# A change to a kernel

A Trainium2 kernel in raw Bass. Each change is traced through the code before it is run; then its result is given, and at the end why.

## The inputs

From the reference program:

~~~python
kernel_name = 'mk_flamingo_gated_d2_seqx_r4_f7d096'
~~~

The reference program's inputs, by name, type and shape:

~~~text
x: float32 [1, 2048, 256]
ctx_2048: float32 [1, 1601, 512]
mask_BxS2_if0: int32 [1, 1601]
mask_BxS2_ik0: int32 [1, 1601]
g_xattn: float32 [2]
g_ffn: float32 [2]
L0_xattn_W_in: float32 [256, 256]
L0_xattn_b_in: float32 [256]
L0_xattn_g_res: float32 [256]
L0_xattn_g_init: float32 [512]
L0_ffn_router_w: float32 [256, 8]
L0_ffn_router_b: float32 [8]
L0_ffn_w1: float32 [8, 256, 2048]
L0_ffn_w2: float32 [8, 1024, 256]
L1_xattn_b: float32 [1]
L1_ffn_rw1: float32 [256, 1024]
L1_ffn_rb1: float32 [1024]
L1_ffn_rw2: float32 [1024, 8]
L1_ffn_rb2: float32 [8]
L1_ffn_w1: float32 [8, 256, 1024]
L1_ffn_b1: float32 [8, 1024]
L1_ffn_w2: float32 [8, 1024, 256]
L1_ffn_b2: float32 [8, 256]
~~~

## The kernel

This version passes the check below. Parts that the changes do not touch are left out, as marked.

~~~python
from contextlib import ExitStack
import numpy as np
import concourse.bass as bass
from concourse import mybir
F32 = mybir.dt.float32
F32R = mybir.dt.float32r
I32 = mybir.dt.int32
U32 = mybir.dt.uint32
BF16 = mybir.dt.bfloat16
ALU = mybir.AluOpType
ACT = mybir.ActivationFunctionType
AX = mybir.AxisListType
P = 128
D = 256
T = 2048
NC = T // P
# ... lines 17 to 19 left out
E = 8
FF = 1024
NT0 = T // P + E - 1
NT1 = 2 * T // P + E - 1
EPS = 1e-5
MASKED = -1e30
BEYOND = -3e38
# ... lines 27 to 34 stand in the diff
    a = np.exp(-dt)
    j = np.arange(P)
    gap = (j[None, :] - j[:, None]).astype(np.float64)
    c[:, C_ID:C_ID + P] = np.eye(P)
    c[:, C_L:C_L + P] = np.where(gap >= 0, np.power(a, np.maximum(gap, 0)), 0.0)
    c[:, C_L2:C_L2 + P] = np.power(a, np.minimum(gap + P, 60.0))
    c[:, C_U:C_U + P] = gap > 0
    c[:, C_ONE:C_ONE + P] = 1.0
    seg = np.ones((E, 32), np.float32)
    seg[:, 0] = 0.0
    c[:, C_SEG:C_SEG + E * 32] = seg.reshape(-1)
    c[:, C_SEG16:C_SEG16 + E * 16] = seg[:, :16].reshape(-1)
    c[:, C_IO8:C_IO8 + E] = np.arange(E)
    c[:, C_IOT:C_IOT + 40] = np.arange(40)
    c[:, C_TP:C_TP + NC] = np.arange(NC)[None, :] * P + j[:, None] + 1
    c[REM:, C_PAD] = BEYOND
# ... lines 51 to 56 stand in the diff
        self.sem, self.n = sem, 0
    def step(self, e, made):
        self.n += 1
        made.then_inc(self.sem, 1)
        e.wait_ge(self.sem, self.n)
def build(nc, cst, x, ctx_2048, plen, kmask, g_xattn, g_ffn, W_in, b_in, g_res, g_init, rw0, rb0, w01, w02,
          att_b, rw1, rb1, rw2, rb2, w11, w12, b12, out):
    es = ExitStack()
    with es:
        def sb(name, shape, dt=F32):
            return es.enter_context(nc.sbuf_tensor(name, shape, dt))[:, :]
        def sem(name):
            return es.enter_context(nc.semaphore(name))
        X = sb("X", [P, NC * D]).rearrange("p (c d) -> p c d", d=D)
        WS = [sb(f"WS{i}", [P, 6144]) for i in range(2)]
        KS = sb("KS", [P, E * NK * P], F32R).rearrange("p (h k) -> p h k", h=E)
        V = sb("V", [P, NK * D]).rearrange("p (c d) -> p c d", d=D)
        Z0 = sb("Z0", [P, 4096])
        Z1 = sb("Z1", [P, 4096])
# ... lines 76 to 79 left out
        CT = sb("CT", [P, C_N])
        SM = sb("SM", [P, SMN])
        SI = sb("SI", [P, 168], I32)
        CK = Z1[:, 0:NK * D].rearrange("p (c d) -> p c d", d=D)
        PQ = es.enter_context(nc.psum_tensor("PQ", [P, 2048], F32))[:, :]
        PB = [PQ[:, 512 * i:512 * i + 512] for i in range(4)]
        PB += [es.enter_context(nc.psum_tensor(f"PB{i}", [P, 512], F32))[:, :] for i in range(4, 8)]
        def scratch(name, rows):
            return nc.dram_tensor(name, [rows, D], F32, kind="Internal").ap()
        dep_d, xn0, xn1, yd = (scratch(n, r) for n, r in (
            ("dep_d", NK * P), ("xn0", P + T), ("xn1", P + T), ("yd", P + T)))
        at = [0]
        def sm(n):
            at[0] += n
            assert at[0] <= SMN, at[0]
# ... lines 95 to 101 stand in the diff
        lg, la, OH = sm(NC * E), sm(NC * E), sm(2 * NC * E)
        inc, rk = sm(2 * NC * E), sm(2 * NC * E)
        m1, m2, pr, tt, pos = sm(NC), sm(NC), sm(2 * NC), sm(NC), sm(2 * NC)
        nti, bi, bas, far = sm(E), sm(E), sm(E), sm(E)
        tile, lane, tabp, row = sm(2 * NC), sm(2 * NC), sm(40), sm(2 * NC)
        mxx, sc7 = sm(40), sm(280)
        VW = V.rearrange("p c d -> p (c d)")
# ... lines 109 to 111 left out
        lenf, vv, hi, lo = sm(NK), sm(NK), sm(NK), sm(NK)
        hst, cn, wrp = sm(NC), sm(NC), sm(4)
# ... lines 114 to 126 left out
        FXT = [Z0[:, 512 + 256 * i:768 + 256 * i] for i in range(2)]
        FS = [Z0[:, 1024 + 512 * i:1536 + 512 * i] for i in range(4)]
        FY = [Z0[:, 3072 + 256 * i:3328 + 256 * i] for i in range(2)]
        FB = [Z0[:, 3584 + 256 * i:3840 + 256 * i] for i in range(2)]
        RW1 = Z0[:, 0:2048].rearrange("p (k n) -> p k n", k=2)
        QT = [Z0[:, 2048 + 128 * i:2176 + 128 * i] for i in range(2)]
        REC, OT = Z0[:, 2304:2816], Z0[:, 2816:3328]
        MP = [Z0[:, 3328 + 16 * i:3344 + 16 * i] for i in range(2)]
        MX = Z0[:, 3360:3364]
        RT = Z0[:, 3368:3384]
        GR0 = [WS[1][:, 2048 + 256 * i:2304 + 256 * i] for i in range(NC)]
        PT = [Z1[:, 512 * i:512 * i + 512] for i in range(8)]
# ... lines 139 to 148 stand in the diff
        d_zero = [sem("d_zero0"), sem("d_zero1")]
        d_dep = [sem(f"d_dep{i}") for i in range(2)]
        d_dg = [sem(f"d_dg{i}") for i in range(4)]
        d_xn = [[sem(f"d_xn{l}{i}") for i in range(4)] for l in range(2)]
        d_up = [[sem(f"d_up{l}{i}") for i in range(2)] for l in range(2)]
        d_down = [[sem(f"d_down{l}{i}") for i in range(2)] for l in range(2)]
        d_bias = [sem(f"d_bias{i}") for i in range(2)]
# ... lines 156 to 162 stand in the diff
        v_u, t_dep, v_dep, v_win = sem("v_u"), sem("t_dep"), sem("v_dep"), sem("v_win")
        v_hin, t_hin, a_ht, t_h, v_x1 = sem("v_hin"), sem("t_hin"), sem("a_ht"), sem("t_h"), sem("v_x1")
        v_xn, t_xn, a_xt, t_lg = sem("v_xn"), sem("t_xn"), sem("a_xt"), sem("t_lg")
        v_la, a_ex, v_oh, t_rank, v_slot, t_tab, v_tab, v_eid = (
            [sem(f"{n}{l}") for l in range(2)] for n in ("v_la", "a_ex", "v_oh", "t_rank", "v_slot", "t_tab", "v_tab", "v_eid"))
        v_flag, t_flag, v_mbh, v_ka, t_ka = (sem(n) for n in ("v_flag", "t_flag", "v_mbh", "v_ka", "t_ka"))
        t_tr, a_tr, t_up, t_down, v_y = (
            [sem(f"{n}{l}") for l in range(2)] for n in ("t_tr", "a_tr", "t_up", "t_down", "v_y"))
        a_silu, v_h, a_h = sem("a_silu"), sem("v_h"), sem("a_h")
        v_x2, v_qn, p_q, t_q, a_q, t_pc, v_pc, v_m, t_m, a_m = (
            sem(n) for n in ("v_x2", "v_qn", "p_q", "t_q", "a_q", "t_pc", "v_pc", "v_m", "t_m", "a_m"))
        t_s, a_p, p_acc, t_v, a_ot, a_rec, t_rec, v_rt, t_ot, v_ot, v_x3 = (
            sem(n) for n in ("t_s", "a_p", "p_acc", "t_v", "a_ot", "a_rec", "t_rec", "v_rt", "t_ot", "v_ot", "v_x3"))
        t_xr, v_xr, v_xg, t_hr, a_hr, t_lm, v_lt, t_lt = (
            sem(n) for n in ("t_xr", "v_xr", "v_xg", "t_hr", "a_hr", "t_lm", "v_lt", "t_lt"))
        vc = Chain(sem("v_own"))
        pc = Chain(sem("p_own"))
        def slot_table(l):
            nt, cc = (NT0, NT1)[l], NC * (1 + l)
            lanes = WS[1][:, 4096 - cc * P:4096].rearrange("p (q n) -> p q n", n=P)
            hot = WS[1][:, 4096:4096 + cc * nt].rearrange("p (q t) -> p q t", t=nt)
            vals = (WS[1][:, 4608:4608 + 2 * cc * nt] if l == 0 else VW[:, 0:2 * cc * nt])
            return lanes, hot, vals.rearrange("p (q s t) -> p q s t", s=2, t=nt)
        bank_of = {}
        def landed(i, slots):
            return 16 * (i // slots + 1)
        def val_done(n, kc, hh):
            before = 80 * n + 4 * kc + 4 * max(0, (kc - 1) // 2)
            return before + hh + (5 if kc and kc % 2 == 0 else 1)
        def acc_done(n, kc, hh):
# ... lines 193 to 199 stand in the diff
                if kc == 0:
                    side = maxima(n + 1) if n < 7 else iter(())
                    next(side, None)
                left = (5, 5, 6)[kc % 3] if kc < NK - 1 else 0
                if n < 8:
                    for hh in range(4):
                        scores(n, kc, hh)
                        if kc:
                            next(side, None)
                        if kc in (2, 3) and n:
# ... lines 210 to 225 stand in the diff
            def turned(ring, key, ins, done):
                b = ring["banks"][ring["n"] % len(ring["banks"])]
                ring["n"] += 1
                bank_of[key] = b
                if ring["free"].get(b):
                    e.wait_ge(*ring["free"][b])
                ring["free"][b] = done
                for i, v in enumerate(ins):
                    t = e.transpose(PB[b][:, i * P:i * P + P], v, ident)
                return t
# ... lines 236 to 256 left out
            for c in range(NC + 2):
                if c < NC:
# ... lines 259 to 265 left out
                    e.transpose(PB[4 + c % 2][:, P:2 * P], HIN[c % 4][:, P:2 * P], ident).then_inc(t_hin, 1)
# ... lines 267 to 277 left out
            for c in range(NC + 1):
                if c < NC:
# ... lines 280 to 283 left out
                    e.transpose(PB[4 + c % 2][:, P:2 * P], XN[c % 4][:, P:2 * P], ident).then_inc(t_xn, 1)
# ... lines 285 to 309 left out
            e.matmul(PB[4][0:1, 0:P], flag[:, 0:1], ident, start=True, stop=True).then_inc(t_flag, 1)
            e.wait_ge(v_flag, 2)
            e.matmul(PB[4][:, 0:1], CT[0:1, C_ONE:C_ONE + P], flag[0:1, 1:2], start=True, stop=True).then_inc(t_flag, 1)
            def experts(l, nt, ring, extra):
                up_n = 2 * FF if l == 0 else FF
                def turn_x(i):
                    e.wait_ge(d_xl[l][i % 4], landed(i, 4))
                    turned(ring, ("x", l, i), [FXL[i % 4][:, k * P:k * P + P] for k in range(2)],
                           (a_tr[l], ring["n"] + 1)).then_inc(t_tr[l], 1)
                    bank_of["xt", l, i] = ring["n"]
                def up(c):
                    i, n = divmod(c, 2)
                    w = WS[i % 2][:, 0:2 * up_n].rearrange("p (k n) -> p k n", k=2)
                    if n == 0:
                        e.wait_ge(a_tr[l], bank_of["xt", l, i])
                        e.wait_ge(d_up[l][i % 2], landed(i, 2))
# ... lines 326 to 337 left out
                def down(c):
# ... lines 339 to 342 left out
                    if n == 0:
                        e.wait_ge(d_down[l][i % 2], landed(i, 2))
# ... lines 345 to 370 left out
            ring = {"banks": (4, 5, 3), "n": 0, "free": dict(ring0["free"])}
            def maxima(n):
# ... lines 373 to 386 left out
                for t4 in range(4):
                    e.wait_ge(a_q, 4 * n + t4 + 1)
                    for i in range(16):
# ... lines 390 to 394 left out
                        if ring["free"].get(b):
                            e.wait_ge(*ring["free"][b])
# ... lines 397 to 406 left out
            def scores(n, kc, hh):
# ... lines 408 to 410 left out
                if g >= 3:
                    e.wait_ge(a_p, g - 2)
                e.matmul(PB[g % 3], KS[:, 4 * (n % 2) + hh, kc * P:kc * P + P], QS[n % 2][:, hh, :],
                         start=True, stop=True).then_inc(t_s, 1)
            def summed(n, kc, start, stop, src):
                for hh in range(4):
                    e.matmul(PB[7][32 * hh:32 * hh + 32, :], ones[:, 0:32], src(hh), start=start, stop=stop,
                             tile_position=(0, 32 * hh)).then_inc(t_v, 1)
            def values(n, kc):
                hf = n % 2
                g = 52 * n + 4 * kc
                e.wait_ge(a_p, g + 4)
                if kc == 0 and n:
                    e.wait_ge(a_ot, n)
                for hh in range(4):
                    e.matmul(PB[6][32 * hh:32 * hh + 32, :], V[:, kc, (4 * hf + hh) * 32:(4 * hf + hh) * 32 + 32],
                             PT[(g + hh) % 16], start=kc == 0, stop=kc == NK - 1,
                             tile_position=(0, 32 * hh)).then_inc(t_v, 1)
                if not on_pool(kc):
                    if kc == 2 and n:
                        e.wait_ge(v_rt, n)
                    summed(n, kc, kc == 2, False, lambda hh: PT[(g + hh) % 16])
                if kc == NK - 1:
                    e.wait_ge(p_acc, acc_done(n, NK - 2, 3))
                    summed(n, kc, False, True, lambda hh: ACC[n % 2][:, 512 * hh:512 * hh + 512])
            def turned_out(n):
                e.wait_ge(a_rec, n + 1)
                for j in range(4):
                    t = e.transpose(PB[7][:, j * P:j * P + P], REC[:, j * P:j * P + P], ident)
                t.then_inc(t_rec, 1)
                e.wait_ge(a_ot, n + 1)
# ... lines 442 to 484 stand in the diff
            experts(1, NT1, ring1, lambda c: None)
        @block.vector
        def _(e):
            def stats(c):
                vc.step(e, e.bn_stats(st6[:, 6 * c:6 * c + 6], X[:, c, :]))
                e.bn_aggr(mv[:, 2 * c:2 * c + 2], st6[:, 6 * c:6 * c + 6]).then_inc(vc.sem, 1)
                vc.n += 1
            def inv_std(a=0, b=NC):
                e.wait_ge(vc.sem, vc.n)
                e.tensor_scalar(rst[:, a:b], var[:, a:b], EPS, None, ALU.add).then_inc(v_pw, 1)
# ... lines 495 to 525 left out
            e.scalar_tensor_tensor(cn[:, 15:16], CT[:, C_LAST:C_LAST + 1], wrp[:, 2:3], cn[:, 15:16],
                                   ALU.mult, ALU.add).then_inc(v_cn, 1)
            e.wait_ge(v_cn, 1)
            vc.step(e, e.tensor_scalar(tt, cn, 1.0, float(S2 - 1), ALU.subtract, ALU.min))
# ... lines 530 to 533 left out
            vc.step(e, e.tensor_tensor(rs, ssk, ssv, ALU.add))
            e.tensor_scalar(rs, rs, 1.0 / (2 * D), EPS, ALU.mult, ALU.add).then_inc(v_pw, 1)
            e.wait_ge(p_pw, 1)
            vc.step(e, e.tensor_scalar(rs, rs, float(np.float32(np.exp(-0.001))), None, ALU.mult))
            def evac_dep(c):
                e.wait_ge(t_dep, c + 1)
# ... lines 540 to 546 stand in the diff
                e.scalar_tensor_tensor(U3[c % 3], CK[:, c, :], rs[:, c:c + 1], gIB, ALU.mult, ALU.mult).then_inc(v_u, 1)
                if c >= 1:
                    evac_dep(c - 1)
            evac_dep(NK - 1)
            e.wait_ge(d_x, 64)
            for c in range(NC):
                stats(c)
            inv_std()
            e.wait_ge(p_pw, 2)
            vc.step(e, e.tensor_tensor(rst2, rst, rst, ALU.mult))
            vc.step(e, e.tensor_tensor(rst2, rst2, var, ALU.mult))
            e.tensor_scalar(rst2, rst2, EPS, None, ALU.add).then_inc(v_pw, 1)
            e.wait_ge(p_pw, 3)
            vc.step(e, e.tensor_tensor(rst2, rst2, rst, ALU.mult))
            for k in range(2):
                e.tensor_scalar(Win[:, k, :], Win[:, k, :], gres[:, k:k + 1], None, ALU.mult).then_inc(v_win, 1)
            for c in range(NC + 2):
                if c < NC:
                    if c >= 4:
                        e.wait_ge(t_hin, c - 3)
                    e.tensor_scalar(HIN[c % 4], X[:, c, :], mean[:, c:c + 1], rst2[:, c:c + 1], ALU.subtract,
                                    ALU.mult).then_inc(v_hin, 1)
                b = c - 2
                if 0 <= b < NC:
                    e.wait_ge(t_h, b + 1)
                    e.wait_ge(d_dg[b % 4], landed(b, 4))
# ... lines 573 to 579 left out
            def route(l, rb, nt, logits):
# ... lines 581 to 595 left out
                if picks == 1:
                    e.tensor_tensor(a3, l3, m1.unsqueeze(2).broadcast_to([P, NC, E]), ALU.subtract).then_inc(v_la[l], 1)
# ... lines 598 to 600 left out
                else:
                    vc.step(e, e.scalar_tensor_tensor(l3, oh[:, 0:NC, :], -3.0e38, l3, ALU.mult, ALU.add))
                    pick(1, m2)
                    e.tensor_tensor(tt, m2, m1, ALU.subtract).then_inc(v_la[l], 1)
# ... lines 605 to 608 left out
                e.tensor_scalar(pr[:, 0:cc], pr[:, 0:cc], tg[:, 2 + l:3 + l], None, ALU.mult).then_inc(v_oh[l], 1)
# ... lines 610 to 620 left out
                vc.step(e, e.tensor_scalar(bas, bas, float(P), float(7 * P), ALU.mult, ALU.add))
                vc.step(e, e.scalar_tensor_tensor(far, CT[:, C_IO8:C_IO8 + E], float(P), bas, ALU.mult, ALU.subtract))
                r3 = rk[:, 0:n].rearrange("p (e c) -> p e c", e=E)
                i3 = inc[:, 0:n].rearrange("p (e c) -> p e c", e=E)
                vc.step(e, e.scalar_tensor_tensor(i3, r3, float(P), far.unsqueeze(2).broadcast_to([P, E, cc]), ALU.is_lt,
                                                  ALU.mult))
                vc.step(e, e.tensor_tensor(r3, r3, bas.unsqueeze(2).broadcast_to([P, E, cc]), ALU.add))
                vc.step(e, e.tensor_tensor(rk[:, 0:n], rk[:, 0:n], inc[:, 0:n], ALU.add))
                vc.step(e, e.tensor_tensor(rk[:, 0:n], rk[:, 0:n], OH[:, 0:n], ALU.mult))
                vc.step(e, e.tensor_reduce(pos[:, 0:cc], rk[:, 0:n].rearrange("p (e c) -> p c e", e=E), AX.X, ALU.add))
                vc.step(e, e.tensor_copy(posi[:, 0:cc], pos[:, 0:cc]))
                vc.step(e, e.tensor_single_scalar(posi[:, 0:cc], posi[:, 0:cc], 7, ALU.arith_shift_right))
# ... lines 633 to 638 stand in the diff
                    vc.step(e, e.tensor_tensor(row[:, k * NC:(k + 1) * NC], CT[:, C_TP:C_TP + NC],
                                               lane[:, k * NC:(k + 1) * NC], ALU.subtract))
                e.scalar_tensor_tensor(vals[:, :, 0, :], row[:, 0:cc].unsqueeze(2).broadcast_to([P, cc, nt]),
                                       float(P - 1), hot, ALU.add, ALU.mult)
                e.tensor_tensor(vals[:, :, 1, :], hot, pr[:, 0:cc].unsqueeze(2).broadcast_to([P, cc, nt]), ALU.mult)
                for q in range(0, cc, 8):
# ... lines 645 to 648 left out
                vc.step(e, e.tensor_tensor(b7, CT[:, C_IOT:C_IOT + nd].unsqueeze(2).broadcast_to([P, nd, 7]),
# ... lines 650 to 657 left out
            e.wait_ge(p_pw, 4)
            for c in range(NC):
                if c >= 4:
                    e.wait_ge(t_xn, c - 3)
                    e.wait_ge(d_xn[0][c % 4], landed(c - 4, 4))
                e.tensor_scalar(XN[c % 4], X[:, c, :], mean[:, c:c + 1], rst[:, c:c + 1], ALU.subtract,
                                ALU.mult).then_inc(v_xn, 1)
# ... lines 665 to 672 left out
            e.tensor_reduce(flag[:, 0:1], ssk, AX.X, ALU.max).then_inc(v_flag, 1)
            e.wait_ge(t_flag, 1)
            e.tensor_reduce(flag[0:1, 1:2], PB[4][0:1, 0:P], AX.X, ALU.max).then_inc(v_flag, 1)
            e.wait_ge(t_flag, 2)
            e.tensor_scalar(flag[:, 2:3], PB[4][:, 0:1], 32.0 ** -0.5, None, ALU.mult).then_inc(v_flag, 1)
            e.wait_ge(v_flag, 3)
            def experts(l, nt, extra):
                def gated(c):
# ... lines 681 to 683 left out
                    e.tensor_tensor(h, h, PB[2 * (c % 2) + 1], ALU.mult).then_inc(v_h, 1)
                def out_row(i):
                    y = PB[6 + i % 2][:, 0:D]
                    e.wait_ge(t_down[l], 2 * i + 2)
                    if i >= 2:
                        e.wait_ge(d_y[l][i % 2], landed(i - 2, 2))
                    if l == 0:
                        e.tensor_scalar(FY[i % 2], y, tabp[:, i:i + 1], None, ALU.mult).then_inc(v_y[l], 1)
                    else:
                        e.wait_ge(d_bias[i % 2], landed(i, 2))
                        vc.step(e, e.tensor_tensor(FY[i % 2], y, FB[i % 2], ALU.add))
                        e.tensor_scalar(FY[i % 2], FY[i % 2], tabp[:, i:i + 1], None, ALU.mult).then_inc(v_y[l], 1)
# ... lines 696 to 701 left out
            def keys(c):
                if c % 2 == 1 and c // 2 < NK:
# ... lines 704 to 708 left out
                    if k >= 2:
                        e.wait_ge(t_tr[0], bank_of["kt", k - 2, 1])
                    e.tensor_copy(a[:, :, 0:32], k3).then_inc(vc.sem, 1)
# ... lines 712 to 716 left out
                    e.wait_ge(vc.sem, vc.n)
                    e.tensor_tensor(a[:, :, 64:96], k3, a[:, :, 0:32].bitcast(F32), ALU.subtract).then_inc(v_ka, 1)
            experts(0, NT0, keys)
            def added(c):
                e.wait_ge(d_yd[c // 4], 16)
                e.tensor_tensor(X[:, c, :], X[:, c, :], GR0[c], ALU.add).then_inc(v_x2, 1)
                e.wait_ge(v_x2, c + 1)
                stats(c)
            def query_norms(a, b):
                e.tensor_scalar(rst2[:, a:b], rst[:, a:b], flag[:, 2:3], None, ALU.mult).then_inc(v_qn, 1)
            def split(j):
# ... lines 728 to 734 left out
                e.tensor_tensor(au[:, :, 99:100], MX.unsqueeze(2), au[:, :, 97:98].bitcast(F32),
                                ALU.subtract).then_inc(v_m, 1)
            def maxima(n):
# ... lines 738 to 752 left out
            def rest_of_x(piece):
# ... lines 754 to 757 left out
                if piece == 43:
                    e.wait_ge(p_pw, 6)
                    query_norms(4, NC)
            def into_x(n, part):
                qg, hf = divmod(n, 2)
                v = X[:, 4 * qg:4 * qg + 4, hf * P:hf * P + P]
                if part == 0:
                    e.wait_ge(t_rec, n + 1)
                    e.reciprocal(RT, PB[7].rearrange("p (g d) -> p g d", d=32)[:, :, 0]).then_inc(v_rt, 1)
                elif part == 1:
                    e.wait_ge(t_ot, n + 1)
                    e.wait_ge(v_rt, n + 1)
                    e.tensor_tensor(OT.rearrange("p (g d) -> p g d", d=32),
                                    PB[bank_of["o", n]].rearrange("p (g d) -> p g d", d=32),
                                    RT.unsqueeze(2).broadcast_to([P, 16, 32]), ALU.mult).then_inc(v_ot, 1)
                elif part == 2:
                    e.wait_ge(v_ot, n + 1)
                    e.scalar_tensor_tensor(v, OT.rearrange("p (c d) -> p c d", c=4), tg[:, 1:2], v, ALU.mult,
                                           ALU.add).then_inc(v_x3, 1)
                elif part >= 4 and hf:
                    e.wait_ge(v_x3, n + 1)
                    stats(4 * qg + part - 4)
            for c in range(4):
                added(c)
            inv_std(0, 4)
            e.wait_ge(p_pw, 5)
# ... lines 784 to 810 stand in the diff
        @block.scalar
        def _(e):
            e.dma_start(CT, cst).then_inc(d_cst, 16)
            e.dma_start(CK[:, 0:12, :], ctx_2048[0:12 * P, 0:D].rearrange("(c p) d -> p c d", p=P)).then_inc(d_ctx, 16)
            e.wait_ge(v_pad, 2)
            e.dma_start(CK[0:REM, 12, :], ctx_2048[12 * P:S2, 0:D]).then_inc(d_ctx, 16)
# ... lines 817 to 823 stand in the diff
            e.activation(tg, gates, ACT.Tanh).then_inc(a_tg, 1)
            e.wait_ge(d_ctx, 80)
            for c in range(NK):
                e.activation(PB[4][:, 0:D], CK[:, c, :], ACT.Square, accum_out=ssk[:, c:c + 1]).then_inc(a_ss, 1)
                e.activation(PB[5][:, 0:D], V[:, c, :], ACT.Square, accum_out=ssv[:, c:c + 1]).then_inc(a_ss, 1)
                e.wait_ge(a_ss, 2 * c + 2)
            for c in range(NC):
# ... lines 831 to 833 left out
                e.activation(HT[c % 4], PB[4 + c % 2][:, 0:D], ACT.Copy).then_inc(a_ht, 1)
            for c in range(NC):
# ... lines 836 to 838 left out
                e.activation(XT[c % 4], PB[4 + c % 2][:, 0:D], ACT.Copy).then_inc(a_xt, 1)
            e.wait_ge(v_la[0], 1)
            e.activation(la, la, ACT.Exp).then_inc(a_ex[0], 1)
            def experts(l, nt, extra):
                def turn_x(i):
                    e.wait_ge(t_tr[l], bank_of["xt", l, i])
                    if i >= 2:
                        e.wait_ge(t_up[l], (2 - l) * 2 * (i - 1))
                    e.activation(FXT[i % 2], PB[bank_of["x", l, i]][:, 0:D], ACT.Copy).then_inc(a_tr[l], 1)
                def gated(c):
# ... lines 849 to 852 left out
                    if l == 0:
                        e.activation(FS[c % 4], PB[2 * (c % 2)], ACT.Silu).then_inc(a_silu, 1)
                    else:
                        for j in range(4):
                            o = 2 * FF + 4 * n + j
                            t = e.activation(FS[c % 4][:, j * P:j * P + P], PB[c % 4][:, j * P:j * P + P], ACT.Silu,
                                             bias=WS[i % 2][:, o:o + 1])
# ... lines 860 to 867 left out
            def keys(c):
                if c % 2 == 0 and 1 <= c // 2 <= NK:
                    k = c // 2 - 1
                    for f in range(2):
                        e.wait_ge(t_tr[0], bank_of["kt", k, f])
# ... lines 873 to 876 left out
            def maxima(n):
# ... lines 878 to 901 left out
            def scores(n, kc, hh):
                g = 52 * n + 4 * kc + hh
                e.wait_ge(t_s, g + 1)
                if g >= 16:
                    m, rest = divmod(g - 16, 52)
                    k, h = divmod(rest, 4)
                    e.wait_ge(t_v, val_done(m, k, h))
                    if on_pool(k):
                        e.wait_ge(p_acc, acc_done(m, k, h))
                e.activation(PT[g % 16], PB[g % 3], ACT.Exp).then_inc(a_p, 1)
            def attended(n):
                e.wait_ge(t_v, 80 * n + 80)
                if n:
                    e.wait_ge(v_x3, n)
                e.activation(OT, PB[6], ACT.Copy).then_inc(a_ot, 1)
# ... lines 917 to 929 stand in the diff
        @block.gpsimd
        def _(e):
            e.memset(zero, 0.0).then_inc(p_set, 1)
            e.memset(nh, -0.5).then_inc(p_set, 1)
            for t in AK + AU:
                e.memset(t[:, :, 96:128].bitcast(F32), 0.0).then_inc(p_set, 1)
# ... lines 936 to 944 left out
            def power(v, n):
                e.wait_ge(v_pw, n)
                e.tensor_tensor(v, v, nh[:, 0:v.shape[1]], ALU.pow).then_inc(p_pw, 1)
# ... lines 948 to 951 left out
            e.wait_ge(d_dep[0], landed(NK - 1, 2))
            e.wait_ge(d_dep[1], landed(NK - 2, 2))
# ... lines 954 to 959 left out
            def experts(l, nt, xn, into, **add):
                def fetch(i):
                    if i >= 4:
                        e.wait_ge(t_tr[l], bank_of["xt", l, i - 4])
                    e.indirect_dma_start(FXL[i % 4], None, xn, bass.IndirectOffsetOnAxis(
                        ap=tabi[:, i:i + 1].bitcast(U32), axis=0)).then_inc(d_xl[l][i % 4], 16)
                def give(i):
                    e.wait_ge(v_y[l], i + 1)
                    if i:
                        e.wait_ge(d_y[l][(i - 1) % 2], landed(i - 1, 2))
# ... lines 970 to 974 left out
                for i in range(4):
                    e.wait_ge(d_xn[l][i], landed(NC - 1, 4))
# ... lines 977 to 983 left out
            def queries(j):
# ... lines 985 to 990 left out
                if j < 2:
                    e.wait_ge(t_tr[0], bank_of["kt", NK - 1, 1])
# ... lines 993 to 1000 left out
                e.tensor_tensor(a[:, 0:4, 32:64], q3, a[:, 0:4, 0:32].bitcast(F32), ALU.subtract).then_inc(p_q, 1)
            power(rst[:, 0:4], 5)
            for j in range(6):
                queries(j)
            def maxima(n):
                yield
                for t4 in range(4):
                    for i in range(16):
                        if n == 1 and t4 == 2 and i == 5:
                            power(rst[:, 4:NC], 6)
                        if i == (12 if n == 1 and t4 == 2 else 6) and 4 * n + t4 + 2 < 32:
# ... lines 1012 to 1017 stand in the diff
                acc = ACC[n % 2][:, 512 * hh:512 * hh + 512]
                e.wait_ge(a_p, g + 1)
                if kc == 1:
                    if n >= 2:
                        e.wait_ge(t_v, 80 * (n - 1))
                    e.tensor_tensor(acc, PT[(g - 4) % 16], PT[g % 16], ALU.add).then_inc(p_acc, 1)
# ... lines 1024 to 1031 stand in the diff
                e.wait_ge(d_y[1][i], landed(NT1 - 1 - (NT1 - 1 - i) % 2, 2))
        @block.sync
        def _(e):
            e.dma_start(leni, plen).then_inc(d_plen, 16)
            for c in range(0, NC, 4):
                e.dma_start(X[:, c:c + 4, :], x[c * P:(c + 4) * P, :].rearrange("(c p) d -> p c d", p=P)).then_inc(d_x, 16)
            e.dma_start(gIB, g_init[:, 0:D].partition_broadcast(P)).then_inc(d_small, 16)
            e.dma_start(bIB, b_in.partition_broadcast(P)).then_inc(d_small, 16)
            e.dma_start(Win, W_in.rearrange("(k p) n -> p k n", p=P)).then_inc(d_small, 16)
            e.dma_start(gres, g_res).then_inc(d_small, 16)
            e.dma_start(gates[:, 0:2], g_xattn.partition_broadcast(P)).then_inc(d_small, 16)
            e.dma_start(gates[:, 2:4], g_ffn.partition_broadcast(P)).then_inc(d_small, 16)
            e.dma_start(attb, att_b.partition_broadcast(P)).then_inc(d_small, 16)
# ... lines 1045 to 1051 stand in the diff
                e.dma_start(dep_d[c * P:(c + 1) * P, :], DR[c % 2]).then_inc(d_dep[c % 2], 16)
            def experts(l, nt, w_up, w_down, free):
                up_n = 4 * FF if l == 0 else 2 * FF + 8
                regs = {}
                def row(i, n):
                    return bass.ds(regs[i] * n, n) if i >= E else slice(i * n, i * n + n)
                def load_up(i):
# ... lines 1059 to 1066 left out
                    e.dma_start(WS[i % 2][:, 0:up_n], w_up[row(i, P), :]).then_inc(d_up[l][i % 2], 16)
                def load_down(i):
                    if i >= 2:
                        e.wait_ge(t_down[l], 2 * (i - 2) + 2)
                    e.dma_start(WS[i % 2][:, 4096:6144], w_down[row(i, P), :]).then_inc(d_down[l][i % 2], 16)
# ... lines 1072 to 1086 left out
            for c in range(NC):
                e.wait_ge(v_xn, c + 1)
                e.dma_start(xn0[(c + 1) * P:(c + 2) * P, :], XN[c % 4]).then_inc(d_xn[0][c % 4], 16)
            def free0(i):
                if i == 1:
                    e.wait_ge(t_tab[0], 1)
                    e.wait_ge(d_xl[0][0], 16)
                    for k in range(4):
                        e.wait_ge(d_xn[0][k], landed(NC - 1, 4))
            experts(0, NT0, w01, w02, free0)
            for i in range(2):
                e.wait_ge(d_y[0][i], landed(NT0 - 1 - (NT0 - 1 - i) % 2, 2))
            for g in range(4):
                e.dma_start(WS[1][:, 2048 + 1024 * g:3072 + 1024 * g].rearrange("p (c d) -> p c d", d=D),
# ... lines 1101 to 1118 stand in the diff
            e.wait_ge(d_res, 64)
            for i in range(2):
                e.wait_ge(d_y[1][i], landed(NT1 - 1 - (NT1 - 1 - i) % 2, 2))
def kernel(x, ctx_2048, mask_BxS2_if0, mask_BxS2_ik0, g_xattn, g_ffn, L0_xattn_W_in, L0_xattn_b_in, L0_xattn_g_res,
           L0_xattn_g_init, L0_ffn_router_w, L0_ffn_router_b, L0_ffn_w1, L0_ffn_w2, L1_xattn_b, L1_ffn_rw1,
           L1_ffn_rb1, L1_ffn_rw2, L1_ffn_rb2, L1_ffn_w1, L1_ffn_b1, L1_ffn_w2, L1_ffn_b2):
    import concourse.bacc as bacc
    from concourse.bass_utils import run_bass_kernel_spmd
    def arr(a, *shape):
        return np.ascontiguousarray(np.asarray(a).reshape(shape))
# ... lines 1129 to 1136 left out
    ins = {
# ... lines 1138 to 1142 left out
        "g_xattn": arr(g_xattn, 1, 2),
        "g_ffn": arr(g_ffn, 1, 2),
        "W_in": np.ascontiguousarray(np.asarray(L0_xattn_W_in).T),
        "b_in": arr(L0_xattn_b_in, 1, D),
        "g_res": by_partition(L0_xattn_g_res, 2),
        "g_init": arr(L0_xattn_g_init, 1, 2 * D),
        "rw0": arr(L0_ffn_router_w, D, E),
        "rb0": arr(L0_ffn_router_b, 1, E),
        "w01": blocks(L0_ffn_w1, 2),
        "w02": blocks(L0_ffn_w2, 8),
# ... lines 1153 to 1159 stand in the diff
        "w12": blocks(L1_ffn_w2, 8),
        "b12": arr(L1_ffn_b2, E, D),
    }
    nc = bacc.Bacc("TRN2", target_bir_lowering=False, num_devices=1)
    args, arrays = {}, {}
    for name, a in ins.items():
        arrays["in_" + name] = a
        args[name] = nc.dram_tensor("in_" + name, a.shape, mybir.dt.from_np(a.dtype), kind="ExternalInput").ap()
    out = nc.dram_tensor("out_0", (P + T, D), F32, kind="ExternalOutput").ap()
# ... lines 1169 to 1171 left out
~~~

## The check

Each version is built for the chip and then run in the instruction-level simulator with its race detector on. The run must end, and the outputs must be finite and agree with the reference within bounds. A version can fail by a data race, a semaphore race, a deadlock, NaN or inf, wrong values, a read of memory that it has not written, or a refusal by the build. The simulator fills memory that was never written with NaN and refuses most reads of bytes that still belong to an earlier tile.

## Change 1, to the kernel above

~~~diff
--- before.py
+++ after.py
@@ -27,8 +27,9 @@
 C_ID, C_L, C_L2, C_U, C_ONE = 0, 128, 256, 384, 512
 C_SEG, C_IO8, C_IOT, C_TP, C_SEG16 = 640, 896, 904, 944, 960
 C_PAD, C_LAST, C_UI, C_I128 = 1088, 1089, 1090, 1218
-C_N = 1346
-SMN = 3112
+C_SEL = 1346
+C_N = 1354
+SMN = 3048
 def constants():
     c = np.zeros((P, C_N), np.float32)
     dt = -np.log(-np.expm1(-0.001))
@@ -51,6 +52,7 @@
     c[P - 1, C_LAST] = 1.0
     c[:, C_UI:C_UI + P] = gap >= 0
     c[:, C_I128:C_I128 + P] = j[None, :]
+    c[:, C_SEL:C_SEL + E] = j[:, None] % 32 == np.arange(E)[None, :]
     return c
 class Chain:
     def __init__(self, sem):
@@ -95,7 +97,7 @@
             return SM[:, at[0] - n:at[0]]
         ident, ones = CT[:, C_ID:C_ID + P], CT[:, C_ONE:C_ONE + P]
         gates, tg, attb, gres = sm(4), sm(4), sm(1), sm(2)
-        rw0s, rb0s, rb1s, rw2s, rb2s = sm(16), sm(8), sm(8), sm(64), sm(8)
+        rw0s, rb0s, rb1s, rb2s = sm(16), sm(8), sm(8), sm(8)
         ssk, ssv, rs, mb = sm(NK), sm(NK), sm(NK), sm(NK)
         st6, mv, rst, rst2, nh = sm(NC * 6), sm(NC * 2), sm(NC), sm(NC), sm(16)
         flag = sm(4)
@@ -139,10 +141,11 @@
         PT += [WS[0][:, 2048 + 512 * i:2560 + 512 * i] for i in range(8)]
         ACC = [WS[i][:, 0:2048] for i in range(2)]
         PIECE = 402
-        XR = [Z1[:, 256 * i:256 * i + 256] for i in range(4)]
-        XG = [Z1[:, 1024 + 1024 * i:2048 + 1024 * i].rearrange("p (k q) -> p k q", k=2) for i in range(2)]
-        HR = [Z1[:, 3072 + 512 * i:3584 + 512 * i] for i in range(2)]
-        LT = Z0[0:8, 2048:2560]
+        XR = [WS[1][:, 5120 + 256 * i:5376 + 256 * i] for i in range(4)]
+        XG = [WS[1][:, o:o + 1024].rearrange("p (k q) -> p k q", k=2) for o in (2048, 3072, 4096, 0)]
+        HR = [Z1[:, 512 * i:512 * i + 512] for i in range(8)]
+        RW2 = VW[:, 2560:2816].rearrange("p (f e) -> p f e", e=32)
+        LT = Z0[:, 2048:2560]
         mean = mv.rearrange("p (c s) -> p c s", s=2)[:, :, 0]
         var = mv.rearrange("p (c s) -> p c s", s=2)[:, :, 1]
         d_plen, d_x, d_cst, d_ctx, d_small = (sem(n) for n in ("d_plen", "d_x", "d_cst", "d_ctx", "d_small"))
@@ -156,7 +159,7 @@
         d_xl = [[sem(f"d_xl{l}{i}") for i in range(4)] for l in range(2)]
         d_y = [[sem(f"d_y{l}{i}") for i in range(2)] for l in range(2)]
         d_yd = [sem(f"d_yd{g}") for g in range(4)]
-        d_rw1, d_res = sem("d_rw1"), sem("d_res")
+        d_rw1, d_rw2, d_res = sem("d_rw1"), sem("d_rw2"), sem("d_res")
         v_pad, p_set, a_tg = sem("v_pad"), sem("p_set"), sem("a_tg")
         v_len, t_plg, v_loh, v_hst, v_cn, v_plug = (sem(n) for n in ("v_len", "t_plg", "v_loh", "v_hst", "v_cn", "v_plug"))
         a_ss, v_pw, p_pw = sem("a_ss"), sem("v_pw"), sem("p_pw")
@@ -193,7 +196,7 @@
             return 24 * n + 4 * (max(kc, 1) // 2) + hh + 1
         def on_pool(kc):
             return kc == 0 or kc % 2 == 1
-        def interleaved(maxima, scores, values, attended, turned_out, into_x):
+        def interleaved(maxima, scores, values, attended, turned_out, into_x, prepared):
             side = iter(())
             for step in range(8 * NK + 1):
                 n, kc = divmod(step, NK)
@@ -210,16 +213,15 @@
                             into_x(n - 1, 4 * (kc - 2) + hh)
                     for _ in range(left - (4 if kc else 0)):
                         next(side, None)
+                    if n == 7 and kc:
+                        prepared(kc - 1)
                 if step:
                     m, j = divmod(step - 1, NK)
                     values(m, j)
                     if j == NK - 1:
                         attended(m)
-                if kc == 1 and n:
+                if kc == 1 and n and n < 8:
                     turned_out(n - 1)
-            turned_out(7)
-            for part in range(8):
-                into_x(7, part)
         block = es.enter_context(nc.Block())
         @block.tensor
         def _(e):
@@ -442,43 +444,55 @@
                 turned(ring, ("o", n), [OT[:, j * P:j * P + P] for j in range(4)], (v_ot, n + 1)).then_inc(t_ot, 1)
             for _ in maxima(0):
                 pass
-            interleaved(maxima, scores, values, lambda n: None, turned_out, lambda n, part: None)
-            def lm(g, f):
-                m = 8 * g + f
-                e.wait_ge(a_hr, m + 1)
-                if f == 0 and g:
+            def prepared(c):
+                e.wait_ge(v_xr, c + 1)
+                turned(ring, ("xr", c), [XR[c % 4][:, k * P:k * P + P] for k in range(2)],
+                       (v_xg, c + 1)).then_inc(t_xr, 1)
+            interleaved(maxima, scores, values, lambda n: None, turned_out, lambda n, part: None, prepared)
+            def hidden(m):
+                g, f = divmod(m, 8)
+                if f == 0:
+                    e.wait_ge(v_xg, 4 * g + 4)
+                if m == 0:
+                    e.wait_ge(d_rw1, 16)
+                    e.wait_ge(a_p, 416)
+                if m >= 3:
+                    e.wait_ge(a_hr, m - 2)
+                for k in range(2):
+                    t = e.matmul(PB[m % 3], RW1[:, k, f * P:f * P + P], XG[g][:, k, :], start=k == 0, stop=k == 1)
+                t.then_inc(t_hr, 1)
+            def partial_logits(h):
+                g, half = divmod(h, 2)
+                e.wait_ge(a_hr, 4 * h + 4)
+                if h == 0:
+                    e.wait_ge(d_rw2, 16)
+                    e.wait_ge(a_ot, 8)
+                if half == 0 and g:
                     e.wait_ge(v_lt, g)
-                e.matmul(PB[6][0:8, :], rw2s[:, 8 * f:8 * f + 8], HR[m % 2], start=f == 0, stop=f == 7).then_inc(t_lm, 1)
-            for g in range(4):
+                for j in range(4):
+                    t = e.matmul(PB[6][32 * j:32 * j + 32, :], RW2[:, 4 * half + j, :], HR[(4 * h + j) % 8],
+                                 start=half == 0, stop=half == 1, tile_position=(0, 32 * j))
+                t.then_inc(t_lm, 1)
+            def logits_of(g):
+                e.wait_ge(v_lt, g + 1)
+                if g == 0:
+                    e.wait_ge(v_rt, 8)
                 for t4 in range(4):
                     c = 4 * g + t4
-                    e.wait_ge(v_xr, c + 1)
-                    turned(ring, ("xr", c), [XR[c % 4][:, k * P:k * P + P] for k in range(2)],
-                           (v_xg, c + 1)).then_inc(t_xr, 1)
-                for f in range(9):
-                    if f < 8:
-                        m = 8 * g + f
-                        if f == 0:
-                            e.wait_ge(v_xg, 4 * g + 4)
-                        if m == 0:
-                            e.wait_ge(d_rw1, 16)
-                            e.wait_ge(a_p, 416)
-                            e.wait_ge(v_rt, 8)
-                            e.wait_ge(a_ot, 8)
-                        if m >= 3:
-                            e.wait_ge(a_hr, m - 2)
-                        for k in range(2):
-                            t = e.matmul(PB[m % 3], RW1[:, k, f * P:f * P + P], XG[g % 2][:, k, :], start=k == 0,
-                                         stop=k == 1)
-                        t.then_inc(t_hr, 1)
-                    if f >= 1:
-                        lm(g, f - 1)
-                e.wait_ge(v_lt, g + 1)
-                for t4 in range(4):
-                    c = 4 * g + t4
-                    t = e.transpose(PB[7][:, c * E:c * E + E], LT[:, t4 * P:t4 * P + P], ident[0:8, 0:8])
+                    t = e.matmul(PB[7][:, c * E:c * E + E], LT[:, t4 * P:t4 * P + P], CT[:, C_SEL:C_SEL + E], start=True,
+                                 stop=True)
                 t.then_inc(t_lt, 1)
-            e.wait_ge(v_xg, NC)
+            for m in range(32 + 4):
+                if m < 32:
+                    hidden(m)
+                if m == 1:
+                    turned_out(7)
+                if m % 4 == 1 and m > 4:
+                    partial_logits((m - 5) // 4)
+                if m % 8 == 3 and m > 8:
+                    logits_of((m - 11) // 8)
+                if 12 <= m < 16:
+                    prepared(m)
             ranks(1)
             tables(1)
             ring1 = {"banks": (4, 5), "n": 0, "free": {}}
@@ -540,7 +554,7 @@
                 if c >= 2:
                     e.wait_ge(d_dep[c % 2], landed(c - 2, 2))
                 e.tensor_tensor(DR[c % 2], PB[6 + c % 2][:, 0:D], bIB, ALU.add).then_inc(v_dep, 1)
-            e.wait_ge(d_small, 192)
+            e.wait_ge(d_small, 176)
             for c in range(NK):
                 if c >= 3:
                     e.wait_ge(t_dep, c - 1)
@@ -633,6 +647,9 @@
                 vc.step(e, e.tensor_copy(tile[:, 0:cc], posi[:, 0:cc]))
                 vc.step(e, e.scalar_tensor_tensor(lane[:, 0:cc], tile[:, 0:cc], -float(P), pos[:, 0:cc], ALU.mult, ALU.add))
                 lanes, hot, vals = slot_table(l)
+                if l == 1:
+                    for i in range(4):
+                        e.wait_ge(d_xn[1][i], landed(NC - 1, 4))
                 vc.step(e, e.tensor_tensor(hot, CT[:, C_IOT:C_IOT + nt].unsqueeze(1).broadcast_to([P, cc, nt]),
                                            tile[:, 0:cc].unsqueeze(2).broadcast_to([P, cc, nt]), ALU.is_equal))
                 for k in range(picks):
@@ -784,27 +801,42 @@
             query_norms(0, 4)
             for _ in maxima(0):
                 pass
-            interleaved(maxima, lambda *a: None, lambda *a: None, lambda n: None, lambda n: None, into_x)
-            inv_std()
-            e.wait_ge(p_pw, 7)
+            def normed(c):
+                if c == 0:
+                    e.wait_ge(p_pw, 7)
+                if c == 12:
+                    e.wait_ge(p_pw, 8)
+                if c >= 4:
+                    e.wait_ge(t_xr, c - 3)
+                    e.wait_ge(d_xn[1][c % 4], landed(c - 4, 4))
+                e.tensor_scalar(XR[c % 4], X[:, c, :], mean[:, c:c + 1], rst[:, c:c + 1], ALU.subtract,
+                                ALU.mult).then_inc(v_xr, 1)
+            def grouped(c):
+                e.wait_ge(t_xr, c + 1)
+                e.tensor_copy(XG[c // 4][:, :, c % 4 * P:c % 4 * P + P],
+                              PB[bank_of["xr", c]][:, 0:D].rearrange("p (k q) -> p k q", k=2)).then_inc(v_xg, 1)
+            def prepared(c):
+                if c == 0:
+                    inv_std(0, 12)
+                    normed(0)
+                if c < 11:
+                    normed(c + 1)
+                grouped(c)
+            interleaved(maxima, lambda *a: None, lambda *a: None, lambda n: None, lambda n: None, into_x, prepared)
+            for part in range(8):
+                into_x(7, part)
+            inv_std(12, NC)
             e.wait_ge(t_v, 640)
+            normed(12)
+            for c in range(12, NC):
+                if c < NC - 1:
+                    normed(c + 1)
+                grouped(c)
             for g in range(4):
-                for t4 in range(4):
-                    c = 4 * g + t4
-                    if c >= 4:
-                        e.wait_ge(t_xr, c - 3)
-                        e.wait_ge(d_xn[1][c % 4], landed(c - 4, 4))
-                    e.tensor_scalar(XR[c % 4], X[:, c, :], mean[:, c:c + 1], rst[:, c:c + 1], ALU.subtract,
-                                    ALU.mult).then_inc(v_xr, 1)
-                    e.wait_ge(t_xr, c + 1)
-                    if g >= 2:
-                        e.wait_ge(t_hr, 8 * (g - 2) + 8)
-                    e.tensor_copy(XG[g % 2][:, :, t4 * P:t4 * P + P],
-                                  PB[bank_of["xr", c]][:, 0:D].rearrange("p (k q) -> p k q", k=2)).then_inc(v_xg, 1)
-                e.wait_ge(t_lm, 8 * g + 8)
+                e.wait_ge(t_lm, 2 * g + 2)
                 if g:
                     e.wait_ge(t_lt, g)
-                e.tensor_copy(LT, PB[6][0:8, :]).then_inc(v_lt, 1)
+                e.tensor_copy(LT, PB[6]).then_inc(v_lt, 1)
             e.wait_ge(t_lt, 4)
             route(1, rb2s, NT1, PB[7][:, 0:NC * E].rearrange("p (c e) -> p c e", e=E))
             experts(1, NT1, lambda c: None)
@@ -817,7 +849,7 @@
             e.dma_start(V[:, 0:12, :], ctx_2048[0:12 * P, D:2 * D].rearrange("(c p) d -> p c d", p=P)).then_inc(d_ctx, 16)
             e.dma_start(V[0:REM, 12, :], ctx_2048[12 * P:S2, D:2 * D]).then_inc(d_ctx, 16)
             e.dma_start(mski, kmask).then_inc(d_ctx, 16)
-            e.wait_ge(d_small, 192)
+            e.wait_ge(d_small, 176)
             e.wait_ge(p_set, 1)
             for l, buf in ((0, xn0), (1, xn1)):
                 e.dma_start(buf[0:P, :], zero).then_inc(d_zero[l], 16)
@@ -917,13 +949,13 @@
                 e.activation(REC, PB[7], ACT.Copy).then_inc(a_rec, 1)
             for _ in maxima(0):
                 pass
-            interleaved(maxima, scores, lambda *a: None, attended, lambda n: None, lambda n, part: None)
+            interleaved(maxima, scores, lambda *a: None, attended, lambda n: None, lambda n, part: None, lambda c: None)
             for m in range(32):
                 f = m % 8
                 e.wait_ge(t_hr, m + 1)
-                if m >= 2:
-                    e.wait_ge(t_lm, m - 1)
-                e.activation(HR[m % 2], PB[m % 3], ACT.Silu, bias=rb1s[:, f:f + 1]).then_inc(a_hr, 1)
+                if m >= 8:
+                    e.wait_ge(t_lm, (m - 8) // 4 + 1)
+                e.activation(HR[m % 8], PB[m % 3], ACT.Silu, bias=rb1s[:, f:f + 1]).then_inc(a_hr, 1)
             e.wait_ge(v_la[1], 1)
             e.activation(tt, tt, ACT.Exp).then_inc(a_ex[1], 1)
             experts(1, NT1, lambda c: None)
@@ -1012,6 +1044,8 @@
                             queries(4 * n + t4 + 2)
                         yield
             def scores(n, kc, hh):
+                if n == 7 and kc == 1 and hh == 0:
+                    power(rst[:, 0:12], 7)
                 if not on_pool(kc) or kc == 0:
                     return
                 g = 52 * n + 4 * kc + hh
@@ -1024,8 +1058,8 @@
                 else:
                     e.wait_ge(p_acc, acc_done(n, kc - 2, hh))
                     e.tensor_tensor(acc, acc, PT[g % 16], ALU.add).then_inc(p_acc, 1)
-            interleaved(maxima, scores, lambda *a: None, lambda n: None, lambda n: None, lambda n, part: None)
-            power(rst, 7)
+            interleaved(maxima, scores, lambda *a: None, lambda n: None, lambda n: None, lambda n, part: None, lambda c: None)
+            power(rst[:, 12:NC], 8)
             e.wait_ge(d_res, 64)
             experts(1, NT1, xn1, out, compute_op=ALU.add)
             for i in range(2):
@@ -1045,7 +1079,6 @@
             e.dma_start(rw0s.rearrange("p (k n) -> p k n", k=2), rw0.rearrange("(k p) n -> p k n", p=P)).then_inc(d_small, 16)
             e.dma_start(rb0s, rb0.partition_broadcast(P)).then_inc(d_small, 16)
             e.dma_start(rb1s, rb1).then_inc(d_small, 16)
-            e.dma_start(rw2s.rearrange("p (k n) -> p k n", k=8), rw2.rearrange("(k p) n -> p k n", p=P)).then_inc(d_small, 16)
             e.dma_start(rb2s, rb2.partition_broadcast(P)).then_inc(d_small, 16)
             for c in range(NK):
                 e.wait_ge(v_dep, c + 1)
@@ -1101,18 +1134,23 @@
                             yd[P + 512 * g:P + 512 * g + 512, :].rearrange("(c p) d -> p c d", p=P)).then_inc(d_yd[g], 16)
             e.wait_ge(t_down[0], 2 * NT0)
             e.dma_start(RW1, rw1.rearrange("(k p) n -> p k n", p=P)).then_inc(d_rw1, 16)
-            for g in range(4):
+            def finished(g):
                 e.wait_ge(v_x3, 2 * g + 2)
                 e.dma_start(out[P + 512 * g:P + 512 * g + 512, :].rearrange("(c p) d -> p c d", p=P),
                             X[:, 4 * g:4 * g + 4, :]).then_inc(d_res, 16)
-            e.wait_ge(t_v, 640)
-            def stored():
-                for c in range(NC):
+            def stored(a, b):
+                for c in range(a, b):
                     e.wait_ge(v_xr, c + 1)
                     e.dma_start(xn1[(c + 1) * P:(c + 2) * P, :], XR[c % 4]).then_inc(d_xn[1][c % 4], 16)
+            for g in range(3):
+                finished(g)
+            stored(0, 12)
+            e.wait_ge(t_v, 640)
+            e.dma_start(RW2, rw2.rearrange("(f p) n -> p f n", p=P)).then_inc(d_rw2, 16)
             def free1(i):
                 if i == 1:
-                    stored()
+                    stored(12, NC)
+                    finished(3)
                     e.wait_ge(t_tab[1], 1)
                     e.wait_ge(d_xl[1][0], 16)
             experts(1, NT1, w11, w12, free1)
@@ -1153,7 +1191,7 @@
         "att_b": arr(L1_xattn_b, 1, 1),
         "rw1": arr(L1_ffn_rw1, D, FF),
         "rb1": by_partition(L1_ffn_rb1, 8),
-        "rw2": arr(L1_ffn_rw2, FF, E),
+        "rw2": np.pad(arr(L1_ffn_rw2, FF, E), ((0, 0), (0, 32 - E))),
         "rb2": arr(L1_ffn_rb2, 1, E),
         "w11": np.concatenate([blocks(L1_ffn_w1, 2), np.asarray(L1_ffn_b1).reshape(E, 8, P).transpose(0, 2, 1)
                                .reshape(E * P, 8)], axis=1),
~~~

### Trace

1. The hunks, in order.
- Constants: `C_SEL` = 1346, `C_N` = 1354, `SMN` = 3048; `constants()` fills SEL.
- `rw2s` (64 columns) is removed from SM.
- `XR` moves to WS[1][5120:6144]. `XG` has four slots at WS[1] 2048, 3072, 4096 and 0. `HR` has eight slots over Z1. `RW2` is VW[2560:2816]. `LT` takes 128 partitions.
- New semaphore `d_rw2`.
- `interleaved` gains `prepared(kc - 1)` at n == 7 and loses its tail.
- Tensor: `prepared`, `hidden`, `partial_logits`, `logits_of` and one loop over m; banks 0-2, 3-5, 6 and 7.
- `d_small` waits go from 192 to 176.
- `route` waits `d_xn[1]`.
- Vector: `normed`, `grouped`, `prepared`, then a tail.
- Scalar: `HR[m % 8]` and a `t_lm` wait.
- GpSimd: `power` 7 and 8.
- Sync: `finished`, `stored(a, b)`, the RW2 load.
- Host: `rw2` padded to 32 columns.

2. Sizes. `SMN` falls by 64, exactly the width of the removed `rw2s`. CT grows by 8 columns, so SBUF use falls. The small loads left on sync are gIB, bIB, Win, gres, two gates, attb, rw0s, rb0s, rb1s and rb2s: 11 × 16 = 176. The count agrees.

3. Does `RW2` touch live data? VW has 13 × 256 = 3328 columns, and 2560:2816 is V chunk 10. The load follows `e.wait_ge(t_v, 640)` on sync. Each n gives 52 + 24 + 4 = 80 increments, so 640 is every values and sum matmul. The layer-1 `vals` need 2 × 32 × 39 = 2496 columns and stay below 2560. Closed.

4. Does `XG[3]`, at WS[1][0:1024], overwrite ACC[1], which n = 7 uses? Only c = 12..15 write it, after the Vector line `e.wait_ge(t_v, 640)`. XG[0..2] and XR lie over GR0; `added` finishes on the same Vector stream long before n = 7. Layer-1 `hot` is WS[1][4096:5344] and crosses XR[0]. The new waits in `route`, landed(15, 4) = 64 on each `d_xn[1][i]`, cover the stores that read it.

5. Does `HR` over Z1 meet PT[0..7]? Scalar writes HR[0] after `t_hr` 1. That matmul follows `values(7, 12)` on TensorE, whose matmuls complete in program order, as the Trainium skill's TensorE page states. The pool's reads end at `acc_done(7, 11, 3)` = 168 + 20 + 3 + 1 = 192, for which TensorE waits before the last sums. Slot reuse at m = 8 waits `t_lm` 1, which covers HR[0..3].

6. Arithmetic of the logits. For h = 2g + half, matmul j uses HR[(4h + j) % 8] and RW2 row 4·half + j, so f = 4·half + j. Each quadrant starts at half 0 and accumulates at half 1. Per the skill's PSUM page, a first matmul clears only the quadrants that it writes, so the four groups in bank 6 do not disturb each other. SEL then sums rows e, 32 + e, 64 + e and 96 + e. The values are right, and all 128 rows of LT are written.

7. Power counts. `v_pw` and `p_pw` 7 are for columns 0:12, and 8 for 12:16. GpSimd reaches `power(rst[:, 0:12], 7)` at n = 7, kc = 1. Vector's `inv_std(0, 12)` in `prepared(0)` needs stats(0..11), finished at n = 6, kc = 3. Neither waits on later work of the other. TensorE's `prepared(0)` waits `v_xr` 1, which follows. Does n = 7 stall further on? `prepared(3)` reuses the bank of ("o", 6) and waits `v_ot` 7, which Vector raises at kc = 2. This closes.

8. Stores. Sync's `stored(0, 12)` now precedes the `t_v` wait, so `normed(4)`..`normed(11)` get their `d_xn[1]` counts. `normed(12)` wants `t_xr` 9 and landed(8, 4) = 48, both given by c up to 11. `stored(12, NC)` sits in `free1(1)`, ahead of its `t_tab` wait.

9. The TensorE loop over m, by hand. m = 0: `hidden(0)` waits `v_xg` 4, `d_rw1` and `a_p` 416. m = 1: `hidden(1)`, then `turned_out(7)`. m = 5: `partial_logits(0)`. m = 8: `hidden(8)` waits `v_xg` 8. m = 9: `partial_logits(1)`, so `t_lm` becomes 2. m = 11: `hidden(11)`; `m % 8 == 3 and m > 8` holds, so `logits_of(0)` runs and its first line is `e.wait_ge(v_lt, g + 1)`, that is `v_lt` ≥ 1. m = 12..15 would run `prepared(12)`..`prepared(15)`, which alone raise `t_xr` to 13..16.

10. Can Vector raise `v_lt` to 1 while TensorE stands at m = 11? The only increment is `e.tensor_copy(LT, PB[6]).then_inc(v_lt, 1)`, in the `for g in range(4)` loop after the `for c in range(12, NC)` loop. Before it Vector runs `into_x(7, 0..7)` (satisfied by `turned_out(7)` at m = 1), `inv_std(12, NC)`, `normed(12)`, `normed(13)` and `grouped(12)`. `grouped(12)` starts with `e.wait_ge(t_xr, 13)`. Only 12 increments have been made, for c = 0..11. The thirteenth is `prepared(12)` at m = 12, behind the blocked `logits_of(0)`.

11. Does another path break the ring? `t_xr` is raised only in the tensor block's `prepared`, and the calls inside `interleaved` stop at kc - 1 = 11. `v_lt` has one site. Both streams are in order and neither branches. TensorE waits `v_lt` 1, Vector waits `t_xr` 13, and each increment is behind the other's wait. Scalar goes on to m = 11 and stops for `t_hr` 13; sync stops in `stored(12, NC)` once it has the stores whose `v_xr` came.

12. Remaining places. `logits_of` into bank 7 follows `v_rt` 8, and LT over REC follows `turned_out(7)` by TensorE order; these would hold. The left-out lines of `turned_out`, `maxima` and `route` cannot supply the missing increments, because `route` comes after the LT loop and only `prepared` touches `t_xr`.

13. Weighing. The buffer moves, counts and arithmetic hold in the printed lines. The crossed wait at m = 11 is met on every schedule, before any output of layer 1's experts. The forecast is a run that stops with TensorE on `v_lt` and Vector on `t_xr`.

Verdict before the run: it deadlocks (chance of passing: 3 in 100).

### Result

The version deadlocked.

~~~text
DeadlockException: Deadlock detected!
simulate(): machine quiescent with 6 timeline(s) still parked — deadlock:
  Core 0: DVE waits for PE, PE waits for DVE.
  Core 0: DVE is stuck at I-8839 (TensorCopy, kernel.py:816): t_xr (Sem230) is 12 and must be >= 13. PE I-4961 (Matmult, kernel.py:236) would add 1, but comes 9 instructions after I-4950, where PE is stuck; 3 more instructions would add to it.
  Core 0: PE is stuck at I-4950 (EventSemaphore, just before kernel.py:482): v_lt (Sem236) is 0 and must be >= 1. DVE I-8853 (TensorCopy, kernel.py:839) would add 1, but comes 8 instructions after I-8839, where DVE is stuck; 3 more instructions would add to it.
  Core 0: PL is stuck at I-13014 (EventSemaphore, just after kernel.py:979): d_res (Sem149) is 48 and must be >= 64. SP I-13874 (DMACopy, kernel.py:1139) would add 16, but comes 2 instructions after I-13870, where SP is stuck.
  Core 0: SP is stuck at I-13870 (DMACopy, kernel.py:1144): v_xr (Sem231) is 14 and must be >= 15. DVE I-8842 (TensorScalarPtr, kernel.py:812) would add 1, but comes 2 instructions after I-8839, where DVE is stuck; 1 more instruction would add to it.
  Core 0: ACT is stuck at I-11231 (EventSemaphore, just before kernel.py:958): t_hr (Sem233) is 12 and must be >= 13. PE I-4957 (Matmult, kernel.py:462) would add 1, but comes 6 instructions after I-4950, where PE is stuck; 19 more instructions would add to it.
~~~

## Trying a fix

Steps 9 to 11 found this fault: PE's park on `v_lt` (0 of 1) and DVE's on `t_xr` (12 of 13) are that ring. All four calls `prepared(12)` to `prepared(15)` must precede `logits_of(0)` at m = 11, so they move to m = 7..10.

~~~diff
--- before.py
+++ after.py
@@ -492,6 +492,6 @@
                 if m % 8 == 3 and m > 8:
                     logits_of((m - 11) // 8)
-                if 12 <= m < 16:
-                    prepared(m)
+                if 7 <= m < 11:
+                    prepared(m + 5)
             ranks(1)
             tables(1)
~~~

`t_xr` reaches 16 before TensorE waits for `v_lt`, so Vector can leave its loop and copy LT. `prepared(12)` needs `v_xr` 13, which rests on `turned_out(7)` at m = 1 and `power` 8, both already reachable. The ring's banks are freed by `v_xg` 11 to 13 and `v_ot` 8. The remaining risk is a hidden race in the moved buffers, since the first run never reached layer 1's routing. Chance of passing: 85 in 100.

The patched version passed the check.

The run confirms that the four turns at m = 7..10 break the ring and the whole check passes; the patched version was not run on a chip. The patch cures the fault. It gives up the turns' late place: `hidden(8)` to `hidden(10)` now stand behind some of them, and `hidden(11)` behind all four. "All four calls ... must precede" holds only while Vector's tail keeps its order; that tail is the other place to mend.

## Why change 1 failed

The rule comes from the code: two in-order streams deadlock when each increment stands behind the other's wait. Before the change both engines went group by group. For each g, TensorE made the four turns before it waited for `v_lt`, and Vector took those four before its copy into LT, so the orders matched. After the change TensorE asked for group 0's copy before the last group's turns, while Vector took every turn first. A chip would hang too (not run): the Trainium skill's page on debugging hangs names an unsatisfiable set of semaphore waits as a cause.

The trace in hindsight. The forecast was right. Steps 9 to 11 decided it, and they hold; the message confirms both waits, and also the Scalar and sync stops that step 11 predicted. Step 12 wrongly counts `turned_out` among the left-out lines; it is printed in full, and nothing rests on this. The trace did not follow Pool to its stop, a wait for `d_res` that hangs on `finished(3)`, behind `stored(12, NC)`. Step 12 rules out the left-out lines of `maxima` and `route` as a source of increments, and the message agrees: it places all that were still to come behind the two waits. The patched version alters only where TensorE makes the last four turns, so its pass shows that the check met no fault in the buffer moves of steps 3 to 5.

To carry over. When a change moves waits or increments on either of two engines that wait for each other, list each engine's waits and increments in its own order and look for a pair where each increment stands behind the other's wait.
